# A change to a kernel

A Trainium2 kernel in Tile for eight cores. Each change is traced through the code before it is run; then its result is given, and at the end why.

## The inputs

From the reference program:

~~~python
kernel_name = 'mk_seq_postln_d2_jaxref_r8_2f73bf'
~~~

The reference program's inputs, by name, type and shape, before any split over the cores:

~~~text
L0_attn_x: bfloat16 [4, 1024, 128]
L0_attn_w_qkv: bfloat16 [128, 384]
L0_attn_b_qkv: bfloat16 [384]
L0_attn_w_proj: bfloat16 [128, 128]
L0_attn_b_proj: bfloat16 [128]
L0_ffn_Wr: bfloat16 [128, 8]
L0_ffn_br: bfloat16 [8]
L0_ffn_W1: bfloat16 [8, 128, 512]
L0_ffn_b1: bfloat16 [8, 512]
L0_ffn_W2: bfloat16 [8, 512, 128]
L0_ffn_b2: bfloat16 [8, 128]
L1_attn_Wq: bfloat16 [128, 128]
L1_attn_bq: bfloat16 [128]
L1_attn_Wk: bfloat16 [128, 128]
L1_attn_bk: bfloat16 [128]
L1_attn_Wv: bfloat16 [128, 128]
L1_attn_bv: bfloat16 [128]
L1_attn_Wo: bfloat16 [128, 128]
L1_attn_bo: bfloat16 [128]
L1_ffn_router_w: bfloat16 [32, 128]
L1_ffn_router_bias: bfloat16 [32]
L1_ffn_gate_w: bfloat16 [32, 128, 128]
L1_ffn_up_w: bfloat16 [32, 128, 128]
L1_ffn_down_w: bfloat16 [32, 128, 128]
L1_ffn_sgate_w: bfloat16 [512, 128]
L1_ffn_sup_w: bfloat16 [512, 128]
L1_ffn_sdown_w: bfloat16 [128, 512]
~~~

## The kernel

This version passes the check below. Parts that the changes do not touch are left out, as marked.

~~~python
import math
import ml_dtypes
import numpy as np
from concourse import bass, mybir
from concourse.kernels.custom_comms.mesh import (
    tile_mesh_allgather_device,
    tile_mesh_alltoall_device,
)
A = mybir.ActivationFunctionType
Op = mybir.AluOpType
BF = mybir.dt.bfloat16
F32 = mybir.dt.float32
X = mybir.AxisListType.X
GROUPS = [list(range(8))]
NT = 512
CAP = 615
BFN = ml_dtypes.bfloat16
BIG = float(np.float32(3.0e38).astype(BFN))
LIMIT = 2.0
def input_shard_spec():
    eight = ("core_a", "core_b", "hbm")
    return {
        "L0_attn_x": (("core_a", "core_b"), None, None),
        "L1_ffn_gate_w": (eight, None, None),
        "L1_ffn_up_w": (eight, None, None),
        "L1_ffn_down_w": (eight, None, None),
    }
def _split3(v):
    parts = []
    r = np.float64(v)
    for _ in range(3):
        p = np.float64(np.float32(r).astype(BFN))
        parts.append(p)
        r = r - p
    return parts
def _consts():
    p = np.arange(128)
    cb = {}
    cb["ident"] = np.eye(128)
    cb["hd"] = (p[:, None] // 8 == np.arange(16)[None, :]).astype(np.float64)
    cb["bd"] = (p[:, None] // 8 == p[None, :] // 8).astype(np.float64)
    start = 2.0 ** (-(2.0 ** (-(math.log2(16) - 3))))
    slopes = [float(np.float32(start * start**i)) for i in range(16)]
    aq = np.zeros((10, 4, 128))
    rowm = np.ones((128, 1))
    ak = np.zeros((10, 4, 128))
    for g in range(4):
        for j in range(4):
            s = _split3(slopes[4 * g + j] * math.sqrt(8.0))
            for i in range(3):
                aq[0, g, 32 * j + 8 + i] = s[i]
                aq[0, g, 32 * j + 11 + i] = s[i]
                ak[1, g, 32 * j + 8 + i] = 1.0
                ak[2, g, 32 * j + 11 + i] = 1.0
                aq[1, g, 32 * j + 14 + i] = 1.0
                aq[2, g, 32 * j + 17 + i] = 1.0
                ak[0, g, 32 * j + 14 + i] = -s[i]
                ak[0, g, 32 * j + 17 + i] = -s[i]
                ak[0, g, 32 * j + 27 + i] = 1.0
            for i in range(7):
                aq[3 + i, g, 32 * j + 20 + i] = 1.0
                ak[3 + i, g, 32 * j + 20 + i] = 1.0
                rowm[32 * j + 20 + i] = 0.0
    n = np.arange(1024)
    pk = np.zeros((10, 1024))
    pk[0] = 1.0
    pk[1] = 64 * (n // 64)
    pk[2] = n % 64
    pq = pk.copy()
    for i in range(7):
        pk[3 + i] = (n % 128) // 16 == i + 1
        pq[3 + i] = np.where((n % 128) // 16 < i + 1, -1.0e4, 0.0)
    rows = np.concatenate([aq.reshape(10, 512), ak.reshape(10, 512), pk, pq], 1).astype(BFN)
    r = np.arange(64)
    mk = np.zeros((128, 2, 64))
    for c in range(2):
        mk[:, c] = np.where(p[:, None] <= 64 * c + r[None, :], BIG, 0.0)
    cm = mk.reshape(128, 128).astype(BFN)
    small = np.zeros((4, 640))
    small[0, 0:128] = 1.0
    small[0, 128:] = np.tile(np.repeat([1.0, 0.0], 128), 2)
    small[1:4, 0:128] = np.array(_split3(1e-8))[:, None]
# ... lines 83 to 99 left out
    def pack(d, dt):
        offs, o, arrs = {}, 0, []
        for k, v in d.items():
            offs[k] = (o, v.shape[1])
            o += v.shape[1]
            arrs.append(v)
        return np.concatenate(arrs, 1).astype(dt), offs
    return pack(cb, BFN), pack(cf, np.float32), rows, cm, small, top
def kernel(tc, ins, outs):
    nc = tc.nc
    out = outs[0]
    (cb_np, cbo), (cf_np, cfo), rows_np, cm_np, small_np, top_np = _consts()
    cb_d = nc.inline_tensor(cb_np, name="const_bf")
    cf_d = nc.inline_tensor(cf_np, name="const_f32")
    rows_d = nc.inline_tensor(rows_np, name="const_rows")
    cm_d = nc.inline_tensor(cm_np, name="const_mask")
    top_d = nc.inline_tensor(top_np, name="const_top")
    small_d = nc.inline_tensor(small_np, name="const_small")
    PS = bass.MemoryType.PSUM
    with tc.tile_pool(name="w", bufs=1) as wp, tc.tile_pool(name="s", bufs=1) as sp:
        x_all = wp.tile([128, 2, 4, 128], BF, name="x_all")
        xin = ins["L0_attn_x"][:, :, :].rearrange("o (h i c r t) d -> (o c) i r h (t d)", h=2, i=4, c=2, r=32, t=2)
        cb = wp.tile([128, cb_np.shape[1]], BF, name="cb")
        nc.scalar.dma_start(out=cb[:], in_=cb_d[:, :])
        for c in range(2):
            for i in range(4):
                eng = nc.sync if i % 2 == 0 else nc.scalar
                eng.dma_start(
                    out=x_all[32 * i : 32 * i + 32, c].rearrange("p (h t) d -> p h (t d)", t=2), in_=xin[c, i]
                )
        wqkv = wp.tile([128, 384], BF, name="wqkv")
        nc.sync.dma_start(out=wqkv[:], in_=ins["L0_attn_w_qkv"][:, :])
        bb = wp.tile([2, 640], BF, name="bb")
        bqd = ins["L0_attn_b_qkv"][:].rearrange("(o n) -> o n", o=1)
        nc.gpsimd.dma_start(
            out=bb[0:1, 128:640].rearrange("p (v n) -> p v n", v=2),
            in_=bqd[:, 128:384].unsqueeze(1).to_broadcast([1, 2, 256]),
        )
        nc.gpsimd.dma_start(out=bb[1:2, :], in_=small_d[0:1, :])
        nc.gpsimd.dma_start(out=bb[0:1, 0:128], in_=bqd[:, 0:128])
        e8 = wp.tile([3, 128], BF, name="e8")
        nc.gpsimd.dma_start(out=e8[:], in_=small_d[1:4, 0:128])
        nc.scalar.preload_act_table_set("natural_log_exp_and_others")
        pid_v = nc.vector.partition_id()
        par_v = pid_v % 2
        bat_v = pid_v // 2
        wpr = wp.tile([128, 128], BF, name="wpr")
        nc.sync.dma_start(out=wpr[:], in_=ins["L0_attn_w_proj"][:, :])
        rowb = wp.tile([1, 1024], BF, name="rowb")
        def row(name, off, n):
            nc.gpsimd.dma_start(out=rowb[:, off : off + n], in_=ins[name][:].rearrange("(o n) -> o n", o=1))
            return rowb[0:1, off : off + n]
        bpr = row("L0_attn_b_proj", 0, 128)
        br = row("L0_ffn_br", 128, 8)
        wr = wp.tile([128, 8], BF, name="wr")
        nc.gpsimd.dma_start(out=wr[:], in_=ins["L0_ffn_Wr"][:, :])
        cf = wp.tile([128, cf_np.shape[1]], F32, name="cf")
        nc.sync.dma_start(out=cf[:], in_=cf_d[:, :])
        w12 = wp.tile([128, 2, 8, 512], BF, name="w12", tag="w12")
        w1 = w12[:, 0]
        w2 = w12[:, 1].rearrange("p e (c d) -> p e c d", c=4)
        b1 = wp.tile([128, 8, 4], BF, name="b1")
        nc.gpsimd.dma_start(out=b1[:], in_=ins["L0_ffn_b1"][:, :].rearrange("e (p c) -> p e c", c=4))
        b2 = wp.tile([128, 8, 128], BF, name="b2")
        nc.gpsimd.dma_start(
            out=b2[:], in_=ins["L0_ffn_b2"][:, :].rearrange("(o e) d -> o e d", o=1).to_broadcast([128, 8, 128])
        )
        w1d = ins["L0_ffn_W1"][:, :, :].rearrange("e d h -> d e h")
        w2d = ins["L0_ffn_W2"][:, :, :].rearrange("e (p c) d -> p e c d", c=4)
        for q in range(4):
            nc.sync.dma_start(out=w1[:, 2 * q : 2 * q + 2], in_=w1d[:, 2 * q : 2 * q + 2])
            nc.sync.dma_start(out=w2[:, 2 * q : 2 * q + 2], in_=w2d[:, 2 * q : 2 * q + 2])
        wat = wp.tile([128, 4, 128], BF, name="wat")
        for i, nm in enumerate(("Wq", "Wk", "Wv", "Wo")):
            nc.sync.dma_start(out=wat[:, i, :], in_=ins["L1_attn_" + nm][:, :])
        bq1 = row("L1_attn_bq", 256, 128)
        bk1 = row("L1_attn_bk", 384, 128)
        bv1 = row("L1_attn_bv", 512, 128)
        bo1 = row("L1_attn_bo", 640, 128)
        rb1 = row("L1_ffn_router_bias", 768, 32)
        rows = wp.tile([10, rows_np.shape[1]], BF, name="rows")
        nc.gpsimd.dma_start(out=rows[:], in_=rows_d[:, :])
        cm = wp.tile([128, 128], BF, name="cm")
        nc.gpsimd.dma_start(out=cm[:], in_=cm_d[:, :])
        top = wp.tile([48, 512], BF, name="top")
        nc.gpsimd.dma_start(out=top[:], in_=top_d[:, :])
        rw1 = wp.tile([32, 128], BF, name="rw1")
        nc.gpsimd.dma_start(out=rw1[:], in_=ins["L1_ffn_router_w"][:, :])
        raw = wp.tile([128, 24, 128], BF, name="raw")
        for k, nm in enumerate(("gate", "up", "down")):
            nc.sync.dma_start(
                out=raw[:, 4 * k : 4 * k + 4], in_=ins[f"L1_ffn_{nm}_w"][:, :, :].rearrange("e a b -> a e b")
            )
        for k, nm in enumerate(("sgate", "sup")):
            nc.sync.dma_start(
                out=raw[:, 12 + 4 * k : 16 + 4 * k], in_=ins[f"L1_ffn_{nm}_w"][:, :].rearrange("(c h) d -> h c d", h=128)
            )
        nc.sync.dma_start(out=raw[:, 20:24], in_=ins["L1_ffn_sdown_w"][:, :].rearrange("d (c h) -> d c h", h=128))
        wt1 = wp.tile([128, 3, 4, 128], BF, name="wt1")
        wt = wp.tile([128, 8, 3, 4, 128], BF, name="wt")
        ws = wp.tile([128, 3, 4, 128], BF, name="ws")
        zz = wp.tile([128, 512], BF, name="zz")
        nc.vector.memset(zz[:], 0.0)
        ones = wp.tile([3, 512], BF, name="ones")
        nc.vector.memset(ones[:], 1.0)
        neg1 = wp.tile([128, 1], F32, name="neg1")
        nc.vector.memset(neg1[:], -1.0)
        epst = wp.tile([128, 1], F32, name="epst")
        nc.vector.memset(epst[:], 1e-5)
        onec = wp.tile([128, 1], BF, name="onec")
        nc.vector.memset(onec[:], 1.0)
        def cbs(k, rows=128):
            o, n = cbo[k]
            return cb[0:rows, o : o + n]
        def cfs(k, rows=128):
            o, n = cfo[k]
            return cf[0:rows, o : o + n]
        ident = cbs("ident")
        ones1 = ones[0:1, 0:128]
        def ln_nb(stt):
            mv, rs, nb = stt
            nc.vector.scalar_tensor_tensor(nb[:], mv[:, :, 0], -1.0, rs[:], Op.mult, Op.mult)
        def ln_stats(xs, tag, later=False):
            T = 2 * len(xs)
            st = sp.tile([128, T, 6], F32, name="st" + tag)
            mv = sp.tile([128, T, 2], F32, name="mv" + tag)
            rs = sp.tile([128, T], F32, name="rs" + tag)
            nb = sp.tile([128, T], F32, name="nb" + tag)
            for t in range(T):
                nc.vector.bn_stats(st[:, t, :], xs[t // 2][:, t % 2, :])
            for t in range(T):
                nc.vector.bn_aggr(mv[:, t, :], st[:, t, :])
            nc.scalar.activation(rs[:], mv[:, :, 1], A.Ln, bias=epst[:])
            nc.scalar.activation(rs[:], rs[:], A.Exp, scale=-0.5)
            if not later:
                ln_nb((mv, rs, nb))
            return mv, rs, nb
        def norm_v(dst, src, stt, t):
            mv, rs, nb = stt
            nc.vector.tensor_scalar(dst, src, mv[:, t, 0:1], rs[:, t : t + 1], Op.subtract, Op.mult)
        def norm_a(dst, src, stt, t):
            mv, rs, nb = stt
            nc.scalar.activation(dst, src, A.Identity, bias=nb[:, t : t + 1], scale=rs[:, t : t + 1])
        def layernorm(xs, tag):
            T = 2 * len(xs)
            stt = ln_stats(xs, tag)
            xf = sp.tile([128, T, 128], F32, name="xf" + tag)
            xh = sp.tile([128, T, 128], BF, name="xh" + tag)
            xl = sp.tile([128, T, 128], BF, name="xl" + tag)
            H = T // 2
# ... lines 250 to 259 left out
        def flat(x):
            return x.rearrange("p t n -> p (t n)")
        s0 = tc.alloc_tile_pool(name="l0", bufs=1)
        pp_ = tc.alloc_tile_pool(name="psP", bufs=1, space=PS)
        pa = tc.alloc_tile_pool(name="psA", bufs=2, space=PS)
        pc = tc.alloc_tile_pool(name="psC", bufs=2, space=PS)
        nbt = [0]
        def bt(shape, dt, name):
            nbt[0] += 1
            return pp_.tile(shape, dt, name=name, tag=f"pv{nbt[0] % 2}")
# ... lines 270 to 273 left out
        def spin(pool, tag, n):
            pz = pool.tile([128, 512], F32, name="pz", tag=tag)
            for _ in range(n):
                nc.tensor.matmul(pz[:], lhsT=zz[:, 0:128], rhs=zz[:], start=True, stop=True)
        spin(pc, "pe", 8)
        xT = s0.tile([128, 2, 512], BF, name="xT")
        for c in range(2):
            pt = pa.tile([128, 512], BF, name="pt", tag="a")
# ... lines 282 to 287 left out
        xoT = sp.tile([128, 512], BF, name="xoT")
        nc.vector.tensor_copy(xoT[:], xT[:, bass.ds(par_v, 1), :].rearrange("p o n -> p (o n)"))
        kf = s0.tile([128, 8, 128], BF, name="kf")
        va = s0.tile([128, 8, 128], BF, name="va")
        ek = s0.tile([128, 8, 128], BF, name="ek")
        for u in range(4):
            if u < 2:
                pk = bt([128, 2, 256], F32, "pk")
            else:
                pk = pc.tile([128, 2, 256], F32, name="pk", tag="ph")
# ... lines 298 to 306 left out
            us = slice(2 * u, 2 * u + 2)
            nc.scalar.activation(ek[:, us, :], pk[:, :, 0:128], A.Exp, bias=neg1[:])
            nc.vector.scalar_tensor_tensor(kf[:, us, :], ek[:, us, :], 1.0, pk[:, :, 0:128], Op.min, Op.max)
            if u % 2 == 0:
# ... lines 311 to 313 left out
        qf = s0.tile([128, 512], BF, name="qf")
        eq = s0.tile([128, 512], BF, name="eq")
        pq = pa.tile([128, 512], F32, name="pq", tag="a")
        nc.tensor.matmul(pq[:], lhsT=bb[:, 0:128], rhs=ones[0:2, :], start=True, stop=False)
        nc.tensor.matmul(pq[:], lhsT=wqkv[:, 0:128], rhs=xoT[:], start=False, stop=True)
        nc.scalar.activation(eq[:], pq[:], A.Exp, bias=neg1[:])
        nc.vector.scalar_tensor_tensor(qf[:], eq[:], 1.0, pq[:], Op.min, Op.max)
        pkv = pa.tile([128, 132], F32, name="pkv", tag="a")
# ... lines 322 to 325 left out
        ksb = s0.tile([128, 128], BF, name="ksb")
        kvb = s0.tile([128, 128], BF, name="kvb")
        ksc = sp.tile([128, 1], F32, name="ksc")
# ... lines 329 to 331 left out
        py1 = [pc.tile([128, 2, 128], F32, name="py1", tag="pe") for _ in range(2)]
# ... lines 333 to 344 left out
        nc.tensor.matmul(pden[:], lhsT=e8[:], rhs=ones[:], start=True, stop=False)
        nc.tensor.matmul(pden[:], lhsT=ksb[:], rhs=qf[:], start=False, stop=True)
        pkw = pa.tile([128, 128], F32, name="pkw", tag="a")
        nc.tensor.matmul(pkw[:], lhsT=kvb[:], rhs=wpr[:], start=True, stop=True)
        kvw = s0.tile([128, 128], BF, name="kvw")
        qn = s0.tile([128, 512], BF, name="qn")
        rden = s0.tile([128, 512], F32, name="rden")
        nc.vector.tensor_copy(kvw[:], pkw[:])
        for i in range(2):
            cs = slice(256 * i, 256 * i + 256)
            nc.scalar.activation(rden[:, cs], pden[:, cs], A.Ln)
            nc.scalar.activation(rden[:, cs], rden[:, cs], A.Exp, scale=-1.0)
            nc.vector.tensor_tensor(qn[:, cs], qf[:, cs], rden[:, cs], Op.mult)
            for t in (2 * i, 2 * i + 1):
                nc.tensor.matmul(
                    py1[i][:, t % 2, :], lhsT=qn[:, 128 * t : 128 * t + 128], rhs=kvw[:], start=False, stop=True,
                    skip_group_check=True,
                )
        wparts = [
            (wt1[:].rearrange("p a e n -> p (a e n)")[:, 0:1024], 0, 8),
            (wt1[:].rearrange("p a e n -> p (a e n)")[:, 1024:1536], 8, 4),
            (ws[:].rearrange("p a e n -> p (a e n)")[:, 0:1024], 12, 8),
            (ws[:].rearrange("p a e n -> p (a e n)")[:, 1024:1536], 20, 4),
        ]
        def wtrans(q):
            dst, base, n = wparts[q]
            pw = bt([128, 1024], BF, "pw")
            for i in range(n):
                nc.tensor.transpose(pw[:, 128 * i : 128 * i + 128], raw[:, base + i, :], ident)
            nc.scalar.copy(dst, pw[:, 0 : 128 * n])
        for q in range(2):
            wtrans(q)
        x1h, x1l = layernorm(py1, "1")
        def top_gates(pl, E, K, tag, T=4):
            bc = [128, T, E]
            m8 = sp.tile([128, T, 8], F32, name="m8" + tag)
            for t in range(T):
                nc.vector.max(m8[:, t, :], pl[:, t, :])
            ex = sp.tile(bc, F32, name="ex" + tag)
            mk = sp.tile(bc, F32, name="mk" + tag)
            nc.vector.tensor_tensor(ex[:], pl[:], m8[:, :, 0:1].to_broadcast(bc), Op.subtract)
            nc.scalar.activation(ex[:], ex[:], A.Exp)
            nc.vector.tensor_tensor(mk[:], pl[:], m8[:, :, K - 1 : K].to_broadcast(bc), Op.is_ge)
            sm = sp.tile([128, T], F32, name="sm" + tag)
            nc.vector.reduce_sum(sm[:], ex[:], axis=X)
            nc.vector.tensor_tensor(ex[:], ex[:], mk[:], Op.mult)
            nc.vector.reciprocal(sm[:], sm[:])
            nc.vector.tensor_tensor(ex[:], ex[:], sm[:].unsqueeze(2).to_broadcast(bc), Op.mult)
            return ex
        def logits(pl, xhT, xlT, w, bias, T=4):
            E = pl.shape[2]
            nc.tensor.matmul(
                flat(pl[:]), lhsT=ones1, rhs=bias.unsqueeze(1).to_broadcast([1, T, E]), start=True, stop=False,
                skip_group_check=True,
            )
            for xx in (xhT, xlT):
                for t in range(T):
                    nc.tensor.matmul(
                        pl[:, t, :], lhsT=xx[:, 128 * t : 128 * t + 128], rhs=w, start=False, stop=True,
                        skip_group_check=True,
                    )
        wqp = sp.tile([128, 4, 128], BF, name="wqp")
        wkp = sp.tile([128, 4, 128], BF, name="wkp")
        aq = sp.tile([10, 4, 128], BF, name="aq")
        ak = sp.tile([10, 4, 128], BF, name="ak")
        pqr = sp.tile([10, 512], BF, name="pqr")
        for wpad, wsrc, aug, asrc, bsrc in ((wqp, wat[:, 0, :], aq, 0, bq1), (wkp, wat[:, 1, :], ak, 512, bk1)):
            nc.gpsimd.memset(wpad[:], 0.0)
            nc.gpsimd.tensor_copy(
                wpad[:].rearrange("p g (j i) -> p (g j) i", i=32)[:, :, 0:8], wsrc.rearrange("p (g i) -> p g i", i=8)
            )
            nc.gpsimd.tensor_copy(aug[:].rearrange("p g n -> p (g n)"), rows[:, asrc : asrc + 512])
            nc.gpsimd.tensor_copy(
                aug[0:1].rearrange("p g (j i) -> p (g j) i", i=32)[:, :, 0:8], bsrc.rearrange("p (g i) -> p g i", i=8)
            )
        pkt = rows[:, 1024:2048]
        nc.vector.tensor_copy(
            pqr[:].rearrange("p (i r) -> p i r", r=64),
            rows[:, 2048:3072].rearrange("p (i c r) -> p c i r", c=2, r=64)[:, bass.ds(par_v, 1), :, :].rearrange("p o i r -> p (o i) r"),
        )
        msk = sp.tile([128, 64], BF, name="msk")
        nc.vector.tensor_copy(
            msk[:], cm[:].rearrange("p (c n) -> p c n", c=2)[:, bass.ds(par_v, 1), :].rearrange("p o n -> p (o n)")
        )
        oe = sp.tile([128, 8, 4, 128], BF, name="oe", tag="oe")
        thr_all = sp.tile([128, 8], F32, name="thr_all")
        w1v = w1.rearrange("p e (h c) -> p e c h", c=4)
        hp = tc.alloc_tile_pool(name="hid", bufs=2)
        gT = s0.tile([8, 512], F32, name="gT")
        gv = s0.tile([8, 512], F32, name="gv")
        x1T = sp.tile([128, 512], BF, name="x1T")
        x1lT = sp.tile([128, 512], BF, name="x1lT")
        for xx, xxT in ((x1h, x1T), (x1l, x1lT)):
            pt = pa.tile([128, 512], BF, name="ptx", tag="a")
            for t in range(4):
                nc.tensor.transpose(pt[:, 128 * t : 128 * t + 128], xx[:, t, :], ident)
            nc.vector.tensor_copy(xxT[:], pt[:])
        pl = bt([128, 4, 8], F32, "pl")
        logits(pl, x1T, x1lT, wr[:], br)
        gm = top_gates(pl, 8, 2, "0")
        nc.scalar.preload_act_table_set("silu_and_others")
        PASSES = 6
        lo = sp.tile([128, PASSES + 1], F32, name="lo")
        def search():
            pg = pa.tile([8, 512], F32, name="pg", tag="a")
            for t in range(4):
                nc.tensor.transpose(pg[:, 128 * t : 128 * t + 128], gm[:, t, :], cfs("ident"))
            nc.vector.tensor_copy(gT[:], pg[:])
            tile_mesh_alltoall_device(tc, gv[:], gT[:], "R S f -> S R f", replica_groups=GROUPS)
            yield
            pvb = bt([128, 512], F32, "pvb")
            nc.tensor.matmul(pvb[:], lhsT=cfs("sel", 8), rhs=gv[:], start=True, stop=True)
            vb = s0.tile([128, 512], F32, name="vb")
            nc.vector.tensor_copy(vb[:], pvb[:])
            thr = sp.tile([128, PASSES + 1], F32, name="thr")
            tb = sp.tile([128, PASSES + 1], F32, name="tb")
            cnt = sp.tile([128, PASSES], F32, name="cnt")
            nn = sp.tile([128, PASSES], F32, name="nn")
            junk = s0.tile([128, 512], F32, name="junk")
            junk2 = s0.tile([128, 16], F32, name="junk2")
            nc.vector.memset(lo[:, 0:1], 0.0)
            ro = cfo["ramp"][0]
            nc.vector.tensor_copy(thr[:, 0:1], cf[:, ro : ro + 1])
            for k in range(PASSES):
                wk = 16.0 ** -(k + 1)
                nc.vector.tensor_scalar(
                    junk[:], vb[:], thr[:, k : k + 1], None, Op.is_ge, Op.add, accum_out=cnt[:, k : k + 1]
                )
                yield
                pcn = pa.tile([128, 16], F32, name="pcn", tag="a")
# ... lines 475 to 493 left out
        def w2_part(e, t):
            pe, he = hes[e]
            for c in range(4):
                nc.tensor.matmul(
                    pe[:, t, :], lhsT=he[:, c, 128 * t : 128 * t + 128], rhs=w2[:, e, c, :],
                    start=(c == 0), stop=(c == 3),
                )
            if t == 3:
                nc.vector.tensor_tensor(
                    oe[:, e], pe[:], b2[:, e, :].unsqueeze(1).to_broadcast([128, 4, 128]), Op.add
                )
        srch = search()
        py = []
        kp = sp.tile([128, 4, 8], F32, name="kp")
        dgs = {}
        def keep():
            nc.vector.tensor_tensor(kp[:], gm[:], thr_all[:].unsqueeze(1).to_broadcast([128, 4, 8]), Op.is_ge)
            nc.vector.tensor_tensor(kp[:], kp[:], gm[:], Op.mult)
            for e in range(8):
                dgs[e] = hp.tile([128, 4, 128], BF, name=f"dg{e}", bufs=1)
            for e in range(8):
                nc.gpsimd.tensor_scalar(dgs[e][:, 3, :], ident, kp[:, 3, e : e + 1], None, Op.mult)
        def diag(e):
            for t in range(3):
                nc.vector.tensor_scalar(dgs[e][:, t, :], ident, kp[:, t, e : e + 1], None, Op.mult)
        def py_start():
            for h in range(2):
                py.append(bt([128, 2, 128], F32, "py"))
                for i, xx in enumerate((x1h, x1l)):
                    nc.tensor.matmul(
                        flat(py[h][:]), lhsT=ident, rhs=flat(xx[:, 2 * h : 2 * h + 2, :]), start=(i == 0), stop=False,
                        skip_group_check=True,
                    )
        def combine(e):
            for t in range(4):
                nc.tensor.matmul(
                    py[t // 2][:, t % 2, :], lhsT=dgs[e][:, t, :], rhs=oe[:, e, t, :], start=False, stop=(e == 7),
                    skip_group_check=True,
                )
# ... lines 533 to 535 left out
        for step in range(36):
# ... lines 537 to 539 left out
            if e < 8:
                if c == 0:
                    hes[e] = (pc.tile([128, 4, 128], F32, name="pe", tag="pe"), hp.tile([128, 4, 512], BF, name="he"))
                ph = pc.tile([128, 512], F32, name="ph", tag="ph")
# ... lines 544 to 552 left out
                diag(step - 23)
            if step in (8, 12):
                wtrans(step // 4)
            if step == 31:
                py_start()
            if step >= 33:
                combine(2 * step - 66)
                combine(2 * step - 65)
        combine(6)
        combine(7)
        spin(pc, "ph", 12)
        nc.scalar.preload_act_table_set("natural_log_exp_and_others")
        x2h, x2l = layernorm(py, "2")
        pt = bt([128, 512], BF, "ptx2")
        for t in range(4):
            nc.tensor.transpose(pt[:, 128 * t : 128 * t + 128], x2h[:, t, :], ident)
        x2T = sp.tile([128, 512], BF, name="x2T")
        nc.vector.tensor_copy(
            x2T[:].rearrange("d (h p t) -> d h t p", h=2, t=2), pt[:].rearrange("d (h t p) -> d h t p", h=2, t=2)
        )
        xg = sp.tile([128, 8, 512], BF, name="xg", tag="xg")
        tile_mesh_allgather_device(tc, xg[:], x2T[:], "R p f -> S p R f", replica_groups=GROUPS)
        hp.release()
        pc.release()
        pa.release()
        s0.release()
        pq_ = tc.alloc_tile_pool(name="psQ", bufs=6, space=PS, reuse_waits="tile")
        prp = tc.alloc_tile_pool(name="pr", bufs=4)
        fp = tc.alloc_tile_pool(name="f1", bufs=3)
        QT = sp.tile([128, 4, 512], BF, name="QT")
        QD = sp.tile([128, 4, 512], BF, name="QD")
        KT = sp.tile([128, 4, 1024], BF, name="KT")
        VA = sp.tile([128, 8, 16, 9], BF, name="VA")
        def q_bank():
            return pq_.tile([128, 512], F32, name="pj", tag="pj")
        mx2 = sp.tile([16, 2], F32, name="mx2")
        mxg = sp.tile([16, 8, 2], F32, name="mxg")
        sq = prp.tile([128, 3, 512], BF, name="P")
        for i, bias in enumerate((bq1, bk1)):
            pn = q_bank()
            nc.tensor.matmul(pn[:], lhsT=bias, rhs=ones[0:1, :], start=True, stop=False)
            nc.tensor.matmul(pn[:], lhsT=wat[:, i, :], rhs=x2T[:], start=False, stop=True)
            nc.scalar.activation(sq[:, i, :], pn[:], A.Square)
        def q_proj(g):
            pj = q_bank()
            nc.tensor.matmul(pj[:], lhsT=aq[:, g, :], rhs=pqr[:], start=True, stop=False)
            nc.tensor.matmul(pj[:], lhsT=wqp[:, g, :], rhs=x2T[:], start=False, stop=True)
            nc.scalar.copy(QD[:, g, :], pj[:])
            return lambda: nc.vector.tensor_scalar(QT[:, g, :], QD[:, g, :], cfs("rowm"), None, Op.mult)
        later = []
        for i in range(2):
            later.append(q_proj(i))
            ph2 = bt([16, 512], F32, "ph2")
            nc.tensor.matmul(ph2[:], lhsT=cbs("hd"), rhs=sq[:, i, :], start=True, stop=True)
            nc.vector.reduce_max(mx2[:, i : i + 1], ph2[:], axis=X)
        tile_mesh_allgather_device(tc, mxg[:], mx2[:], "R p c -> S p R c", replica_groups=GROUPS)
        tile_mesh_allgather_device(
            tc, wt[:].rearrange("p r a e n -> p r (a e n)"), wt1[:].rearrange("p a e n -> p (a e n)"),
            "R p f -> S p R f", replica_groups=GROUPS,
        )
        nc.gpsimd.memset(VA[:], 1.0)
        for i in range(2, 4):
            later.append(q_proj(i))
        for fn in later:
            fn()
        rwT = sp.tile([128, 32], BF, name="rwT")
        prw = bt([128, 32], BF, "prw")
        nc.tensor.transpose(prw[:], rw1[:], cb[0:32, 0:32])
        nc.vector.tensor_copy(rwT[:], prw[:])
        kts = [(g, 0) for g in range(4)] + [("v", 0)] + [(g, 1) for g in range(4)] + [("v", 1)]
        def k_pre(k, pj):
            g, c = kts[k]
            if g == "v":
                lh, rh = ones1, bv1.unsqueeze(1).to_broadcast([1, 4, 128])
            else:
                lh, rh = ak[:, g, :], pkt[:, 512 * c : 512 * c + 512]
            nc.tensor.matmul(pj[:], lhsT=lh, rhs=rh, start=True, stop=False, skip_group_check=True)
        def k_main(k, pj):
            g, c = kts[k]
            if g == "v":
                for v in range(4):
                    kb = 4 * c + v
                    nc.tensor.matmul(
                        pj[:, 128 * v : 128 * v + 128], lhsT=xk[:, 128 * kb : 128 * kb + 128], rhs=wat[:, 2, :],
                        start=False, stop=True, skip_group_check=True,
                    )
                nc.vector.tensor_copy(
                    VA[:, 4 * c : 4 * c + 4, :, 0:8], pj[:].rearrange("p (k h e) -> p k h e", h=16, e=8)
                )
                return
            cs = slice(512 * c, 512 * c + 512)
            nc.tensor.matmul(pj[:], lhsT=wkp[:, g, :], rhs=xk[:, cs], start=False, stop=True, skip_group_check=True)
            if k in (0, 2, 5, 6, 8):
                nc.scalar.copy(KT[:, g, cs], pj[:])
            else:
                nc.vector.tensor_copy(KT[:, g, cs], pj[:])
        pjs = [q_bank() for _ in range(6)]
        for k in range(6):
            k_pre(k, pjs[k])
        spin(pp_, "pv0", 6)
        xk = sp.tile([128, 1024], BF, name="xk")
        xgv = xg[:].rearrange("p (b c) f -> p b c f", c=2)
        for c in range(2):
            nc.vector.tensor_copy(
                xk[:].rearrange("p (i c r) -> p c i r", c=2, r=64)[:, c],
                xgv[:, bass.ds(bat_v, 1), c, :].rearrange("p o (i r) -> p (o i) r", r=64),
            )
        for k in range(6):
            k_main(k, pjs[k])
            if k == 4:
                mxa = sp.tile([16, 2], F32, name="mxa")
                safe = sp.tile([16, 1], BF, name="safe")
                nc.vector.reduce_max(mxa[:], mxg[:].rearrange("p r c -> p c r"), axis=X)
                nc.vector.tensor_tensor(mxa[:, 0:1], mxa[:, 0:1], mxa[:, 1:2], Op.mult)
                nc.vector.tensor_scalar(safe[:], mxa[:, 0:1], 8.0 * LIMIT * LIMIT, None, Op.is_lt)
        flag = sp.tile([1, 1], mybir.dt.int32, name="flag")
        for k in range(6, 10):
            pj = q_bank()
            k_pre(k, pj)
            k_main(k, pj)
            if k == 6:
                pfl = bt([1, 1], F32, "pfl")
                nc.tensor.matmul(pfl[:], lhsT=safe[:], rhs=onec[0:16, :], start=True, stop=True)
                nc.vector.tensor_scalar(flag[:], pfl[:], -1.0, 16.0, Op.mult, Op.add)
        unsafe = nc.values_load(
            flag[0:1, 0:1], engines=(mybir.EngineType.PE, mybir.EngineType.DVE), min_val=0, max_val=16
        )
        pq_.release()
        px = tc.alloc_tile_pool(name="psX", bufs=2, space=PS, reuse_waits="tile")
        def s_tile():
            return px.tile([128, 3, 512], F32, name="S", tag="S")
        def shift_by_max():
            f2 = prp.tile([128, 3, 256], F32, name="fb2", tag="P")
            f3 = prp.tile([128, 3, 512], BF, name="fb3", tag="P")
            m2 = f3[:, 0, 0:128]
            mq = f3[:, 0, 128:384]
            nc.vector.tensor_copy(
                m2.rearrange("p (a n) -> p a n", a=2), msk[:].unsqueeze(1).to_broadcast([128, 2, 64])
            )
            pm = bt([128, 128], BF, "pm")
            nc.tensor.transpose(pm[:], m2, ident)
            half = BIG / 2
            nc.vector.memset(mq[64:128, 0:128], 0.0)
            nc.vector.memset(mq[0:64, 128:256], -half)
            for i in range(2):
                r = slice(64 * i, 64 * i + 64)
                nc.vector.tensor_scalar(mq[r, 128 * i : 128 * i + 128], pm[r, :], 0.5, half, Op.mult, Op.subtract)
            mx = f2[:, 0, 0:64].rearrange("p (t h) -> p t h", t=4)
            heads = [(g, j) for j in range(4) for g in range(4)]
            for t in range(4):
                nk = 256 * (t + 1)
                per = 1536 // nk
                for h0 in range(0, 16, per):
                    hs = heads[h0 : h0 + per]
                    S = s_tile()
                    sv = S[:].rearrange("p b n -> p (b n)")
                    for i, (g, j) in enumerate(hs):
                        r = slice(32 * j, 32 * j + 32)
                        a = nk * i
                        while a < nk * i + nk:
                            b = min(nk * i + nk, (a // 512 + 1) * 512)
                            nc.tensor.matmul(
                                sv[:, a:b], lhsT=QT[r, g, 128 * t : 128 * t + 128],
                                rhs=KT[r, g, a - nk * i : b - nk * i], start=True, stop=False,
                                tile_position=(32 * j, 0), skip_group_check=True,
                            )
                            a = b
                        nc.tensor.matmul(
                            sv[:, a - 256 : a], lhsT=ident, rhs=mq, start=False, stop=True, skip_group_check=True
                        )
                    n = len(hs)
# ... lines 724 to 734 left out
                nc.tensor.transpose(pm[:, 128 * t : 128 * t + 128], f3[:, 1, 48 * t : 48 * t + 48], ident)
            nc.vector.tensor_copy(f3[0:48, 2, :], pm[:])
            for g in range(4):
                pj = bt([128, 512], F32, "pjm")
                nc.tensor.matmul(pj[:], lhsT=aq[:, g, :], rhs=pqr[:], start=True, stop=False)
                nc.tensor.matmul(pj[:], lhsT=wqp[:, g, :], rhs=x2T[:], start=False, stop=False)
                nc.tensor.matmul(
                    pj[:], lhsT=top[:, 128 * g : 128 * g + 128], rhs=f3[0:48, 2, :], start=False, stop=True
                )
                nc.vector.tensor_copy(QD[:, g, :], pj[:])
                nc.vector.tensor_scalar(QT[:, g, :], QD[:, g, :], cfs("rowm"), None, Op.mult)
        with tc.If(unsafe > 0):
            shift_by_max()
        banks = []
        half_end = []
        for hf in range(2):
            b0 = 4 * hf
            if hf:
                for kb in range(0, 4, 2):
                    for g in range(4):
                        for j in range(4):
                            banks.append([(g, j, kb, 0, 256, 256), (g, j, kb + 1, 256, 256, 256)])
            q0 = 256 * hf
            for g in range(4):
                for j in range(4):
                    banks.append([
                        (g, j, b0, 0, q0, 256), (g, j, b0 + 3, 256, q0 + 192, 64), (g, j, b0 + 1, 320, q0 + 64, 192),
                    ])
            for j in range(4):
                banks.append([(g, j, b0 + 2, 128 * g, q0 + 128, 128) for g in range(4)])
            half_end.append(len(banks))
        NCH = len(banks) // 3
        pv = [pp_.tile([128, 2, 16, 9], F32, name="pv0", tag="pv0"), None]
        started = [False, False]
        Ps = {}
        def diag_offs(segs):
            offs = [s[3] for s in segs if s[4] == 64 * s[2]]
            if offs == [0, 128, 256, 384]:
                return [(0, 4, 128)]
            if offs == [0, 256, 320]:
                return [(0, 1, 64), (256, 2, 64)]
            assert offs == []
            return []
        def qk(k):
            S = s_tile()
            P = prp.tile([128, 3, 512], BF, name="P")
            bk = banks[3 * k : 3 * k + 3]
            n = max(len(s) for s in bk)
            for i in range(n):
                for b, segs in enumerate(bk):
                    if i >= len(segs):
                        continue
                    (g, j, kb, off, q0, N) = segs[i]
                    r = slice(32 * j, 32 * j + 32)
                    ks_ = KT[r, g, 128 * kb : 128 * kb + 128]
                    parts = [(QT, 0, N)]
                    if q0 == 64 * kb:
                        parts = [(QD, 0, 64)] + ([(QT, 64, N - 64)] if N > 64 else [])
                    for qsrc, o, w in parts:
                        nc.tensor.matmul(
                            S[:, b, off + o : off + o + w], lhsT=ks_, rhs=qsrc[r, g, q0 + o : q0 + o + w],
                            start=True, stop=True, tile_position=(32 * j, 0),
                        )
            nc.scalar.activation(P[:], S[:], A.Exp, scale=1.0 / math.sqrt(8.0))
            Ps[k] = P
        def mask(k):
            P = Ps[k]
            bk = banks[3 * k : 3 * k + 3]
            b = 0
            while b < 3:
                d = diag_offs(bk[b])
                e_ = b
                while e_ < 3 and diag_offs(bk[e_]) == d:
                    e_ += 1
                for (o, cnt_, step) in d:
                    pvw = P[:, b:e_, o : o + cnt_ * step].rearrange("p b (s n) -> p b s n", n=step)[:, :, :, 0:64]
                    nc.vector.tensor_tensor(
                        pvw, pvw, msk[:].unsqueeze(1).unsqueeze(1).to_broadcast([128, e_ - b, cnt_, 64]), Op.min
                    )
                b = e_
        def pvm(k):
            P = Ps.pop(k)
            for b, segs in enumerate(banks[3 * k : 3 * k + 3]):
                for (g, j, kb, off, q0, N) in segs:
                    h = 4 * g + j
                    for t in range(4):
                        n0 = max(128 * t, q0)
                        n1 = min(128 * t + 128, q0 + N)
                        if n1 <= n0:
                            continue
                        p0 = n0 % 128
                        nc.tensor.matmul(
                            pv[t // 2][p0 : p0 + n1 - n0, t % 2, h, :], lhsT=P[:, b, off + n0 - q0 : off + n1 - q0],
                            rhs=VA[:, kb, h, :], start=not started[t // 2], stop=True, skip_group_check=True,
                        )
                        started[t // 2] = True
        wgd = [nc.dram_tensor(f"wg_scratch{i}", [32, 256], BF) for i in range(2)]
        wbc = [wp.tile([128, 32, 256], BF, name=f"wbc{i}", tag=("w12", "big")[i]) for i in range(2)]
        res = {}
        def post(hf):
            s = str(hf)
            tag = "pv" + s
            ts = slice(2 * hf, 2 * hf + 2)
            rc1 = sp.tile([128, 2, 16], F32, name="rc1" + s)
            o1 = sp.tile([128, 2, 128], BF, name="o1" + s)
            nc.vector.reciprocal(rc1[:], pv[hf][:, :, :, 8])
            nc.vector.tensor_tensor(
                o1[:].rearrange("p t (h e) -> p t h e", e=8), pv[hf][:, :, :, 0:8],
                rc1[:].unsqueeze(3).to_broadcast([128, 2, 16, 8]), Op.mult,
            )
            yield
            pt = pp_.tile([128, 256], BF, name="pto" + s, tag=tag)
            for t in range(2):
                nc.tensor.transpose(pt[:, 128 * t : 128 * t + 128], o1[:, t, :], ident)
            o1T = sp.tile([128, 128, 2], BF, name="o1T" + s)
            nc.vector.tensor_copy(o1T[:].rearrange("p a b -> p (a b)"), pt[:])
            if hf == 1:
                pp = pp_.tile([128, 2, 128], F32, name="pp" + s, tag="pv0")
            else:
                yield
                pp = pp_.tile([128, 2, 128], F32, name="pp" + s, tag=tag)
            nc.tensor.matmul(
                flat(pp[:]), lhsT=ones1, rhs=bo1.unsqueeze(1).to_broadcast([1, 2, 128]), start=True, stop=False,
                skip_group_check=True,
            )
            for xx in (x2h, x2l):
                nc.tensor.matmul(
# ... lines 862 to 869 left out
            pt = pp_.tile([128, 2, 256], BF, name="ptx" + s, tag=tag)
            x3T = sp.tile([128, 2, 256], BF, name="x3T" + s)
# ... lines 872 to 876 left out
            pl3 = pp_.tile([128, 2, 32], F32, name="pl3" + s, tag=tag)
            logits(pl3, x3T[:, 0, :], x3T[:, 1, :], rwT[:], rb1, T=2)
            ex3 = top_gates(pl3, 32, 4, "3" + s, T=2)
            s4 = sp.tile([128, 2], F32, name="s4" + s)
# ... lines 881 to 883 left out
            wg = sp.tile([128, 2, 32], BF, name="wg" + s)
            nc.vector.tensor_tensor(wg[:], ex3[:], s4[:].unsqueeze(2).to_broadcast([128, 2, 32]), Op.mult)
            yield
            pg3 = pp_.tile([32, 256], BF, name="pg3" + s, tag=tag)
            for t in range(2):
                nc.tensor.transpose(pg3[:, 128 * t : 128 * t + 128], wg[:, t, :], ident)
            wgT = sp.tile([32, 256], BF, name="wgT" + s)
# ... lines 891 to 902 left out
        for k in range(NCH):
# ... lines 904 to 910 left out
            elif k == last0 - 1:
                pv[1] = pp_.tile([128, 2, 16, 9], F32, name="pv1", tag="pv1")
# ... lines 913 to 918 left out
        pg_ = tc.alloc_tile_pool(name="psG", bufs=3, space=PS, reuse_waits="tile")
        def finish(hf):
            s = str(hf)
            nc.scalar.preload_act_table_set("natural_log_exp_and_others")
            y4 = sp.tile([128, 2, 128], BF, name="y4" + s)
# ... lines 924 to 933 left out
            yg = sp.tile([128, 8, 2, 128], BF, name="yg" + s, tag=("oe", "xg")[hf])
# ... lines 935 to 945 left out
        def gating(hf, n_, force=None):
            if n_ < 2 or (hf, n_) in xws:
                return
            xT_ = res[hf][2][:, 0, :]
            i0 = 2 * (n_ - 2)
            xw = fp.tile([128, 2, 256], BF, name="xw", bufs=16)
            eng = nc.gpsimd if n_ % 4 == 3 else nc.vector
            eng.tensor_tensor(
                xw[:], wbc[hf][:, i0 : i0 + 2, :], xT_.unsqueeze(1).to_broadcast([128, 2, 256]), Op.mult
            )
            xws[hf, n_] = xw
        def gate_up(hf, n_):
# ... lines 958 to 965 left out
            pgt = pg_.tile([128, 512], F32, name="pgt")
            put = pg_.tile([128, 512], F32, name="put")
# ... lines 968 to 975 left out
        def act_pair(hf, n_):
            pgt, put, wsl = gu[hf, n_]
            sg = fp.tile([128, 512], BF, name="sg")
            nc.scalar.activation(sg[:], pgt[:], A.Silu)
            hh = fp.tile([128, 2, 256], BF, name="hh", bufs=4)
            if n_ % 3 == 2:
                us = fp.tile([128, 512], BF, name="us")
                nc.scalar.copy(us[:], put[:])
                nc.vector.tensor_tensor(flat(hh[:]), us[:], sg[:], Op.mult)
            else:
                nc.vector.tensor_tensor(flat(hh[:]), put[:], sg[:], Op.mult)
            gu[hf, n_] = (hh, wsl)
        def down(hf, n_):
            hh, wsl = gu.pop((hf, n_))
            for i in range(2):
                for t in range(2):
                    nc.tensor.matmul(
                        py4[hf][:, t, :], lhsT=hh[:, i, 128 * t : 128 * t + 128], rhs=wsl[i][:, 2],
                        start=False, stop=True, skip_group_check=True,
                    )
        py4 = {}
        def resid(hf):
            x3h, x3l, x3T = res[hf]
            py4[hf] = pp_.tile([128, 2, 128], F32, name=f"py4{hf}", tag=f"pv{hf}")
            for i, xx in enumerate((x3h, x3l)):
                nc.tensor.matmul(
                    flat(py4[hf][:]), lhsT=ident, rhs=flat(xx[:]), start=(i == 0), stop=False, skip_group_check=True
                )
# ... lines 1004 to 1006 left out
        def more(n):
            for _ in range(n):
                if ng[0] < 18:
                    gating(0, ng[0])
                    ng[0] += 1
# ... lines 1012 to 1043 left out
        prp.release()
        pp_.release()
~~~

## The check

Each version is built for the chip and then run in the instruction-level simulator with its race detector on. The run must end, and the outputs must be finite and agree with the reference within bounds. A version can fail by a data race, a semaphore race, a deadlock, NaN or inf, wrong values, a read of memory that it has not written, or a refusal by the build. The simulator fills memory that was never written with NaN and refuses most reads of bytes that still belong to an earlier tile. Tile gives a tile its slot at its first write; tiles of one tag take their slots in the order in which the code first writes them, while other ready work may be reordered; a deadlock over slots is found when the kernel is built.

## Change 1, to the kernel above

~~~diff
--- before.py
+++ after.py
@@ -795,7 +795,7 @@
                             S[:, b, off + o : off + o + w], lhsT=ks_, rhs=qsrc[r, g, q0 + o : q0 + o + w],
                             start=True, stop=True, tile_position=(32 * j, 0),
                         )
-            nc.scalar.activation(P[:], S[:], A.Exp, scale=1.0 / math.sqrt(8.0))
+            nc.scalar.activation(P[:], S[:], A.Exp, scale=40.0 / math.sqrt(8.0))
             Ps[k] = P
         def mask(k):
             P = Ps[k]
~~~

### Trace

1. The diff has one hunk, in `qk(k)`. The immediate `scale` of the `A.Exp` activation reading `S` and writing `P` goes from `1/sqrt(8)` = 0.3536 to `40/sqrt(8)` = 14.142. `S` is three PSUM banks [128, 3, 512] F32 from `px`, tag "S". `P` is [128, 3, 512] BF in `prp`, tag "P", bufs 4. Shapes, tags, indices and instruction count stay the same.

2. Could ordering, slots or legality change? The operands are the same two access patterns, and the scale was already an immediate. By the Trainium skill's ScalarE page, ACTIVATE takes scale as an immediate and computes `func(scale * in + bias)`. Nothing is added to a queue and no tile is first written elsewhere, so B, C, D, G and H gain nothing from this hunk.

3. What does `S` hold? The content part comes from `wqp`/`wkp` in rows 32j+0..7, and the position part from `aq`/`ak`. Row 0 of `aq` puts the split slope in slots 8..13. `ak[1]` and `ak[2]` put the key's `64 * (n // 64)` and `n % 64` opposite them. Slots 14..19 carry the query position against `-s[i]`. Thus S = q·k + slope·sqrt(8)·(key − query). With the old scale that is the score divided by sqrt(8) plus slope·(key − query). The new scale multiplies both parts by 40.

4. Is the content part bounded? The guard is `8.0 * LIMIT * LIMIT` = 32 against the product of the largest squared norms, so on the safe path |q·k| is at most about 5.66. The old exponent contribution is at most 2; the new one is at most 80. For allowed keys the position term is zero or negative, so exp(80), about 5.5e34, still fits fp32 and bf16. The self key has at least exp(−80), about 1.8e-35, so the denominator is not zero. Allowed entries alone do not overflow on this path.

5. What of future keys on the diagonal, evaluated before masking? The first chunk has `banks[0]` = (g=0, j=0, kb=0, off 0, q0 0, N 256). Since `q0 == 64 * kb`, `parts` is `(QD, 0, 64)` then `(QT, 64, 192)`. `QD` keeps slots 20..26, whose product is −1.0e4 when the key's 16-row group exceeds the query's group. Inside one 16-row group nothing is subtracted: `pq[3+i]` is 0 for `(n % 128) // 16 >= i + 1`, and key group 0 has no indicator at all. So key 15 against query 0 keeps its positive bias.

6. Numbers for that element: `start` = 2^(−0.5) = 0.7071 is head 0's slope. The bias in S is 0.7071·2.8284·15 = 30.0. The old exponent is 10.6 plus at most 2, so exp is about 3e5 at most. The new exponent is 30.0·14.142 = 424, give or take 80, hence at least 344. Fp32 exp overflows above about 88.7. The skill's ScalarE page gives +Inf for exp of +Inf; a result above e^344 has no finite fp32 or bf16 form either. The store into `P[15, 0, 0]` is therefore +inf. For parity 1 the same pair is key 79 and query 64: group 4 both, distance 15, same value.

7. Does the mask prevent it? `mask(k)` runs `Op.min` against `msk`, whose entry for p = 15, r = 0 is 0 because `p <= 64c + r` is false. Then min(inf, 0) is 0, so `pvm` would probably receive a clean zero. This removes the infinity only after the activation has written it to `P`. It closes the route to the output, not the infinity on the way.

8. Does the unsafe branch avoid it? `shift_by_max` is partly left out. Its printed end adds a per-query, per-head shift through `top` at `QD`. If that subtracts the largest allowed score, a future key would generally still lie well above it at slope 0.7071, so the branch is no dependable rescue.

9. Middle and last trips: in half 1, `b0` = 4 and `q0` = 256 again selects `QD` for kb 4, and kb 4..7 meet the same 16-row groups. Low-slope heads overflow less: 15·slope·40 falls below 88 once slope is under about 0.15. Several heads overflow in every diagonal group.

10. Values, if the infinities were tolerated: allowed keys get softmax at 40 times the logits and 40 times the distance penalty. The weighted sum moves toward the allowed key with the largest score, and row normalisation does not cancel a factor inside exp. The later `wat[:, 3]` projection, routing and experts would see another attention result.

11. Ranking: the infinity at the first `qk(0)` is met before any output comparison, whatever the schedule on the safe path. Wrong values come second. The forecast is a non-finite value written into `P` by the exp; if only outputs were examined, wrong values would be expected.

Verdict before the run: it produces NaN or inf (chance of passing: 4 in 100).

### Result

The version produced NaN or inf.

~~~text
concourse.bass_interp.WorkerFailure: Worker process crashed during simulation: 1 (exit code 1), 2 (exit code 1), 3 (exit code 1), 4 (exit code 1), 5 (exit code 1), 6 (exit code 1), 7 (exit code 1), 8 (exit code 1)
Worker 1 raised bass_rust.NonfiniteError: dt.float32@S_1314_set:[[1536, 128], [1, 1536]]_acted has 1245 nonfinite elements, 0.63323974609375%
(The other workers' errors are in this exception's `raised`, and on stderr.)
~~~

## Why change 1 failed

Another version passed the same check. Against the failing version:

~~~diff
--- before.py
+++ after.py
@@ -16,7 +16,7 @@
 CAP = 615
 BFN = ml_dtypes.bfloat16
 BIG = float(np.float32(3.0e38).astype(BFN))
-LIMIT = 2.0
+LIMIT = 70.0
 def input_shard_spec():
     eight = ("core_a", "core_b", "hbm")
     return {
@@ -177,8 +177,9 @@
         bv1 = row("L1_attn_bv", 512, 128)
         bo1 = row("L1_attn_bo", 640, 128)
         rb1 = row("L1_ffn_router_bias", 768, 32)
-        rows = wp.tile([10, rows_np.shape[1]], BF, name="rows")
-        nc.gpsimd.dma_start(out=rows[:], in_=rows_d[:, :])
+        rows = wp.tile([128, rows_np.shape[1]], BF, name="rows")
+        nc.gpsimd.memset(rows[:], 0.0)
+        nc.gpsimd.dma_start(out=rows[0:10, :], in_=rows_d[:, :])
         cm = wp.tile([128, 128], BF, name="cm")
         nc.gpsimd.dma_start(out=cm[:], in_=cm_d[:, :])
         top = wp.tile([48, 512], BF, name="top")
@@ -405,9 +406,9 @@
                     )
         wqp = sp.tile([128, 4, 128], BF, name="wqp")
         wkp = sp.tile([128, 4, 128], BF, name="wkp")
-        aq = sp.tile([10, 4, 128], BF, name="aq")
-        ak = sp.tile([10, 4, 128], BF, name="ak")
-        pqr = sp.tile([10, 512], BF, name="pqr")
+        aq = sp.tile([128, 4, 128], BF, name="aq")
+        ak = sp.tile([128, 4, 128], BF, name="ak")
+        pqr = sp.tile([128, 512], BF, name="pqr")
         for wpad, wsrc, aug, asrc, bsrc in ((wqp, wat[:, 0, :], aq, 0, bq1), (wkp, wat[:, 1, :], ak, 512, bk1)):
             nc.gpsimd.memset(wpad[:], 0.0)
             nc.gpsimd.tensor_copy(
@@ -613,7 +614,7 @@
         nc.gpsimd.memset(VA[:], 1.0)
         for i in range(2, 4):
             later.append(q_proj(i))
-        for fn in later:
+        for fn in later[0:2]:
             fn()
         rwT = sp.tile([128, 32], BF, name="rwT")
         prw = bt([128, 32], BF, "prw")
@@ -649,7 +650,6 @@
         pjs = [q_bank() for _ in range(6)]
         for k in range(6):
             k_pre(k, pjs[k])
-        spin(pp_, "pv0", 6)
         xk = sp.tile([128, 1024], BF, name="xk")
         xgv = xg[:].rearrange("p (b c) f -> p b c f", c=2)
         for c in range(2):
@@ -657,6 +657,8 @@
                 xk[:].rearrange("p (i c r) -> p c i r", c=2, r=64)[:, c],
                 xgv[:, bass.ds(bat_v, 1), c, :].rearrange("p o (i r) -> p (o i) r", r=64),
             )
+        for fn in later[2:4]:
+            fn()
         for k in range(6):
             k_main(k, pjs[k])
             if k == 4:
@@ -795,7 +797,7 @@
                             S[:, b, off + o : off + o + w], lhsT=ks_, rhs=qsrc[r, g, q0 + o : q0 + o + w],
                             start=True, stop=True, tile_position=(32 * j, 0),
                         )
-            nc.scalar.activation(P[:], S[:], A.Exp, scale=40.0 / math.sqrt(8.0))
+            nc.scalar.activation(P[:], S[:], A.Exp, scale=1.0 / math.sqrt(8.0))
             Ps[k] = P
         def mask(k):
             P = Ps[k]
~~~

`scale=40.0 / math.sqrt(8.0)` makes the exponent 40 times too large. In each 64-query diagonal block, `QD` lowers only keys of a later 16-row group; a later key in the query's own group keeps a positive position term and is meant to be cleared afterwards by `Op.min` with `msk`.

Head 0 has slope 0.7071. At distance 15 its term was about 10.6 in the exponent and is now about 424. Fp32 exp ends near 88.7, so the activation emits infinities before `mask(k)` runs.

The message names `S_1314_set`, 1536 columns on 128 partitions, with the suffix `_acted`; 1245 of 196608 is its 0.633 percent. The rule comes from the message: a non-finite activation result stops the run, later masking notwithstanding. That the elements are masked future keys is likely; it names neither keys nor chunk.

The repair restores `scale=1.0 / math.sqrt(8.0)`, which removes the overflow for those keys and the altered softmax too: a cure. The other lines that differ, `LIMIT` among them, are not needed for it: the kernel above passed without them and differs from the failing version in the scale alone.

Without the check, the infinities would meet a mask entry of 0, and allowed keys stay finite on the safe path. The 40-fold sharper softmax would remain; its output error is not run. On a chip nothing objects to the infinities, which the mask replaces by 0, so for the reported fault only the checker objects.

The trace in hindsight. Steps 5 and 6 decided it: the unblocked key in the query's own 16-row group and its exponent of about 424, on the safe path less at most 80 of content, far above 88.7. Step 7 rightly placed the infinity before the mask. 

Step 8, "no dependable rescue", rested on the partly printed `shift_by_max`, and step 10's `wat[:, 3]` projection on lines not printed.

The result settles that the checker stops at the activation. It does not settle which branch ran or which chunk stopped: counting position terms alone, heads 0 to 2 of the first chunk give 12 times (78 + 66 + 45) = 2268 overflows, against the reported 1245. Step 10's second fault, the sharper softmax, is absent from the passing version.

To carry over. When the scale inside an exp changes and masking comes after it, put the largest not-yet-masked score through the new scale against the fp32 limit near 88.7, as well as the allowed scores.
